# A change to a kernel

A Trainium2 kernel in raw Bass. Each change is traced through the code before it is run; then its result is given, and at the end why.

## The inputs

From the reference program:

~~~python
kernel_name = 'mk_seq_preln_d2_jaxref_r4_0e266a'
~~~

The reference program's inputs, by name, type and shape:

~~~text
L0_attn_x: float32 [1, 4096, 256]
L0_attn_Wk: float32 [64, 256]
L0_attn_Wv: float32 [64, 256]
L0_attn_Wq: float32 [64, 256]
L0_attn_fast_alpha: float32 []
L0_attn_slow_alpha: float32 []
L0_attn_nm_w1: float32 [128, 64]
L0_attn_nm_b1: float32 [128]
L0_attn_nm_w2: float32 [64, 128]
L0_attn_nm_b2: float32 [64]
L0_attn_ir_w1: float32 [64, 256]
L0_attn_ir_b1: float32 [64]
L0_attn_ir_w2: float32 [1, 64]
L0_attn_ir_b2: float32 [1]
L0_attn_pw: float32 [3, 256]
L0_attn_Wo: float32 [256, 64]
L0_attn_norm_w: float32 [64]
L0_ffn_w_router: float32 [256, 8]
L0_ffn_w1: float32 [8, 256, 1024]
L0_ffn_b1: float32 [8, 1024]
L0_ffn_w2: float32 [8, 1024, 256]
L0_ffn_b2: float32 [8, 256]
L1_attn_time_decay: float32 [256]
L1_attn_time_first: float32 [256]
L1_attn_W_tm: float32 [256, 768]
L1_attn_g1: float32 [256]
L1_attn_b1: float32 [256]
L1_attn_tmk: float32 [1, 1, 256]
L1_attn_tmv: float32 [1, 1, 256]
L1_attn_tmr: float32 [1, 1, 256]
L1_attn_W_cm: float32 [256, 1024]
L1_attn_W_cp: float32 [1024, 256]
L1_attn_g2: float32 [256]
L1_attn_b2: float32 [256]
L1_attn_cmk: float32 [1, 1, 256]
L1_attn_cmr: float32 [1, 1, 256]
L1_ffn_w1_w: float32 [1024, 256]
L1_ffn_w1_s: float32 [1024]
L1_ffn_w2_w: float32 [1024, 256]
L1_ffn_w2_s: float32 [1024]
L1_ffn_h1_w: float32 [1024, 1024]
L1_ffn_h1_s: float32 [1024]
L1_ffn_h2_w: float32 [1024, 1024]
L1_ffn_h2_s: float32 [1024]
L1_ffn_w3_w: float32 [256, 1024]
L1_ffn_w3_s: float32 [256]
~~~

## The kernel

This version passes the check below. Parts that the changes do not touch are left out, as marked.

~~~python
import concourse.bass as bass
from concourse import mybir
from contextlib import ExitStack
S, D, DS, HID, NE = 4096, 256, 64, 1024, 8
CH = 128
NC = S // CH
KT = D // 128
BT = 512
NB = S // BT
CPB = BT // CH
PJ = 3 * DS + 3
LOGIT = 0.8472978603872034
# ... lines 13 to 18 stand in the diff
for _n, _r, _c in SW_SIZES:
# ... lines 20 to 23 left out
MT = MT_FULL + MIN_TILES * NE
class Steps:
    def __init__(self, eng, sem):
        self.eng, self.sem, self.done, self.here, self.at = eng, sem, 0, 0, None
# ... lines 28 to 31 left out
        self.at, self.per, self.here = i, per, 0
# ... lines 33 to 35 left out
        self.at, self.here = None, 0
# ... lines 37 to 44 left out
def build(nc, A):
    fp32, f32r, i32, u32 = mybir.dt.float32, mybir.dt.float32r, mybir.dt.int32, mybir.dt.uint32
    ALU, ACT, AX = mybir.AluOpType, mybir.ActivationFunctionType, mybir.AxisListType
    ds = bass.ds
    ctx = ExitStack()
    with ctx:
        def sem(name):
            return ctx.enter_context(nc.semaphore(name))
        psem = ctx.enter_context(ExitStack())
        first_sems = []
        def sem1(name):
            first_sems.append(psem.enter_context(nc.semaphore(name)))
            return first_sems[-1]
        def bank(name):
            return ctx.enter_context(nc.psum_tensor(name, [128, 512], fp32))
        shapes = (("w1", D, HID), ("w2", D, HID), ("h1", HID, HID), ("h2", HID, HID), ("w3", HID, D))
        WORDS = sum(r * c for _, r, c in shapes)
        raw_d = nc.dram_tensor("ffn_copy", (WORDS,), fp32, kind="Internal").ap()
        raw, o = {}, 0
        for n, rows, cols in shapes:
# ... lines 65 to 71 stand in the diff
        def f32(ap):
            return ap.bitcast(fp32)
        ident = sb("ident", [128, 128])
# ... lines 75 to 82 stand in the diff
        sc8 = sb("sc8", [128, 8])
# ... lines 84 to 89 left out
        CK = WORDS // (128 * NC)
        lowb = sb("lowb", [128, CK], i32)
# ... lines 92 to 98 stand in the diff
        SF = sb("SF", [128, NC, 2], to=pz)
        LG = sb("LG", [128, NC, NE], to=pz)
        cnt8 = sb("cnt8", [128, 4, NE], to=pz)
        iota8 = sb("iota8", [128, CPB, NE], to=pz)
        pa = ctx.enter_context(ExitStack())
# ... lines 104 to 115 left out
        mv = sb("mv", [128, NC, 2], to=pa)
# ... lines 117 to 131 left out
        X = st2f[:, 1024:2048].rearrange("p (a b c d n) -> p a b c d n", a=2, b=2, c=2, d=2)
        KR = sb("KR", [128, 2, 2, 2, DS], to=pa)
        L = sb("L", [128, 2, 2, 2, 4, 128], to=pa)
# ... lines 135 to 144 left out
        pick = sb("pick", [128, CPB, NE], to=pa)
# ... lines 146 to 149 left out
        thr_i = sb("thr_i", [128, S // TT], i32, to=pa)
        thr = sb("thr", [128, S // TT], to=pa)
# ... lines 152 to 158 stand in the diff
        ld_x = [sem(f"x_loaded_{n}") for n in range(XL)]
# ... lines 160 to 163 left out
        z_rdy, zp_ps, zT_rdy = sem1("z_ready"), sem1("zT_in_psum"), sem1("zT_ready")
# ... lines 165 to 170 left out
        sq_rdy, sq_done = sem("sqrt_wanted"), sem("sqrt_done")
        kq_rdy, kqt_ps, kqt_rdy = sem1("kq_ready"), sem1("kqT_in_psum"), sem1("kqT_ready")
        g_ps, l_rdy = sem1("gram_in_psum"), sem1("L_ready")
        sq_ps, sq_cp = sem1("square_in_psum"), sem1("square_taken")
        ap_ps, ap_rdy = sem1("LX_in_psum"), sem1("X_ready")
        yt_ps, yt_rdy = sem1("YT_in_psum"), sem1("YT_ready")
        w_ps, w_rdy, f_rdy, pp_ps, pp_rdy = (sem1("Yf_in_psum"), sem1("w_ready"), sem1("state_ready"), sem1("pred_in_psum"), sem1("pred_taken"))
        po_st, gc_ps, gc_rdy, ns_rdy, nst_ps, o_rdy, ot_ps, oT_rdy, wo_ps, x1_rdy = (
# ... lines 179 to 184 stand in the diff
            sem1("logits_taken"), sem1("ranks_taken"), sem1("counts_so_far_ready"))
        z1_rdy, z1_ps, z1T_rdy, lg_ps = (sem1("z1_ready"), sem1("z1T_in_psum"), sem1("z1T_ready"),
                                        sem1("logits_in_psum"))
        rk_rdy, rk_ps, sl_rdy, scat = sem1("mask_ready"), sem1("ranks_in_psum"), sem("slots_ready"), sem("rows_scattered")
        ck_ld, ck_st = [sem(f"check_loaded_{q}") for q in range(2)], sem1("check_taken")
        assert WORDS == NC * 128 * CK
        bulk = sem("weights_copied_and_zeros_stored")
# ... lines 192 to 203 left out
        def _(sp):
            for n in range(XL):
                cs = slice(XP[n], XP[n + 1])
                sp.dma_start(x_tok[:, cs, :], x_tok_d[:, cs, :]).then_inc(ld_x[n], 16)
            sp.dma_start(vec[:, 0:11, :], A["vectors"].rearrange("p (n k) -> p n k", k=KT)).then_inc(v_ld, 16)
            sp.wait_ge(nu_out, NB)
            sp.dma_start(raw_d, A["ffn"]).then_inc(bulk, 16)
            sp.wait_ge(consts, 2)
# ... lines 212 to 218 stand in the diff
        RSTD, RK, RQ, US, P0, P1, P2, UN, QKD, RO, IMP, T0, T1, T2, T3, RST1 = range(16)
        NG_, VE, NM, M1, M2, UB, RKU = IMP, RK, RQ, P0, P1, RSTD, RST1
        EARLY = (NB - 4) * CPB
        first_bank = (4, 1)
        TURNS = NC // 2
        LAST = NB - 1
# ... lines 225 to 284 left out
        def _(dve):
            V = nc.vector
            go = steps.on(dve)
            def blk(b):
                return slice(b * CPB, (b + 1) * CPB)
# ... lines 290 to 298 left out
            def variances_of(cs):
                V.tensor_scalar(small[:, T0, cs], mv[:, cs, 1], 1e-5, None, ALU.add).then_inc(sq_rdy, 1)
            def deviations(cs, group):
                dve.wait_ge(sq_done, group)
# ... lines 303 to 309 stand in the diff
            dve.wait_ge(ld_s, 16)
# ... lines 311 to 518 left out
            bc = lambda a: a.rearrange("p (c o) -> p c o", o=1).broadcast_to([128, CPB, NE])
            three = lambda a: a.rearrange("p (c e) -> p c e", e=NE)
            def take_logits(b):
                dve.wait_ge(lg_ps, b + 1)
                V.tensor_copy(LG[:, blk(b), :], three(B[bank_of(b, "logits")][:, 0:CPB * NE])).then_inc(lg_tk, 1)
# ... lines 524 to 538 stand in the diff
                V.tensor_tensor(rkoh[:, :, :, :], OH[:, blk(b), :, :], rank, ALU.mult).then_inc(rk_tk, 1)
            def places(b):
                dve.wait_ge(rk_tk, b + 1)
                go(V.tensor_reduce(SF[:, blk(b), :], rkoh[:, :, :, :], AX.X, ALU.add))
                V.tensor_copy(slotz[:, blk(b), :], SF[:, blk(b), :]).then_inc(sl_rdy, 1)
                go(V.tensor_reduce(cnt8[:, 0, :], mask[:, :, :].rearrange("p c e -> p e c"), AX.X, ALU.add))
                V.tensor_tensor(seen[:, (b + 1) % 2, :], seen[:, b % 2, :], cnt8[:, 0, :], ALU.add).then_inc(sn_rdy, 1)
                dve.wait_ge(sn_rdy, b + 1)
            def at(u, parity, lag, stage, *args):
                b = block_of(u, parity, lag)
                if b is not None:
                    stage(b, *args)
            def turn(u):
                t, p, deltas, head, tail = u, u % 2, u < TURNS, u + 1 < TURNS, 1 <= u <= TURNS
                if deltas:
                    apply(t, p, 0)
# ... lines 555 to 560 stand in the diff
                    key_sums(LAST - 1)
                    neuron_rows(LAST)
                if deltas:
                    apply(t, p, 1)
                if u == 0:
                    importance(LAST)
                    key_sums(LAST)
                    dve.sem_inc(sq_rdy, 1)
# ... lines 569 to 605 left out
# ... lines 606 to 615 stand in the diff
            for u in range(TURNS):
                turn(u)
            t, b5, b6, b7 = TURNS - 1, LAST - 2, LAST - 1, LAST
# ... lines 619 to 631 left out
            neurons(b7)
            variances(b6)
            norm(b6)
# ... lines 635 to 662 stand in the diff
            go(V.tensor_tensor(over[:, :, :], wide,
                               thr[:, :].rearrange("p (o t) -> p o t", o=1).broadcast_to([128, NE, S // TT]), ALU.is_gt))
            go(V.tensor_reduce(cnt8[:, 3, :], over[:, :, :], AX.X, ALU.add))
# ... lines 666 to 671 left out
        def _(act):
# ... lines 673 to 677 left out
            def roots(n, cs):
                act.wait_ge(sq_rdy, n)
                A_.activation(small[:, T0, cs], small[:, T0, cs], ACT.Sqrt).then_inc(sq_done, 1)
# ... lines 681 to 698 left out
            def blk(b):
                return slice(b * CPB, (b + 1) * CPB)
# ... lines 701 to 757 left out
            def out_root(b):
                act.wait_ge(ro_rdy, b + 1)
                A_.activation(small[:, RO, blk(b)], small[:, RO, blk(b)], ACT.Sqrt).then_inc(ro_d, 1)
            def out_columns(b):
                act.wait_ge(ot_ps, b + 1)
# ... lines 763 to 775 stand in the diff
                act.wait_ge(z1_ps, 2 * b + k + 1)
                if b >= 1 and k == 0:
                    act.wait_ge(lg_ps, b)
                A_.activation(zT[:, 0, k, :], B[bank_of(b, "z")[k]][:, :], ACT.Copy).then_inc(z1T_rdy, 1)
            def at(u, parity, lag, stage, *args):
                b = block_of(u, parity, lag)
                if b is not None:
                    stage(b, *args)
            def turn(u):
# ... lines 785 to 804 left out
                if u == 0:
                    key_roots(6, slice(EARLY, NC))
# ... lines 807 to 812 stand in the diff
# ... lines 813 to 858 left out
            b6, b7 = LAST - 1, LAST
# ... lines 860 to 863 left out
            decays(b7)
            norm_root(b6)
            o_squares(b7)
# ... lines 867 to 883 stand in the diff
# ... lines 884 to 1063 left out
            def at(u, parity, lag, stage, *args):
                b = block_of(u, parity, lag)
                if b is not None:
                    stage(b, *args)
# ... lines 1068 to 1152 left out
        pb = ctx.enter_context(ExitStack())
        KH = HID // 128
        w1_d = A["w1"].rearrange("e (k p) n -> e p k n", p=128)
        w2_d = A["w2"].rearrange("e (k p) n -> e p k n", p=128)
        w1s = [[sb(f"w1_{q}{h}", [128, KT, HID], f32r, to=pb) for h in "hl"] for q in range(2)]
# ... lines 1158 to 1164 stand in the diff
        yt = sb("yt", [128, 2, D], to=pb)
        ew_free, ew_rdy, ex_done = (sem("expert_stage_free"), sem("expert_weights_split"), sem("expert_done"))
        eb_ld, xg_ld, xt_ps, xT_rdy = (sem("expert_biases_loaded"), sem("rows_loaded"), sem("rows_T_in_psum"),
                                       sem("rows_T_split"))
# ... lines 1169 to 1174 stand in the diff
            nc.tensor.matmul(out, a[0], b[0], start=first, stop=False)
            nc.tensor.matmul(out, a[0], b[1], start=False, stop=False)
            return nc.tensor.matmul(out, a[1], b[0], start=False, stop=last)
        def expert_tiles(eng, step):
            for e in range(NE):
                t0 = eng.value_load(tiles0[0:1, e:e + 1], min_val=MIN_TILES * e, max_val=MT - MIN_TILES * (NE - e))
# ... lines 1181 to 1184 left out
        def tile_count(eng):
            return eng.value_load(tiles0[0:1, NE:NE + 1], min_val=MIN_TILES * NE, max_val=MT)
# ... lines 1187 to 1189 left out
        def _(sp):
            sp.dma_start(b1s[:, :], A["b1T"]).then_inc(eb_ld, 16)
            for e in range(NE):
                sp.dma_start(b2s[:, e, :], A["b2"][e:e + 1, :].broadcast_to([128, D])).then_inc(eb_ld, 16)
            def weights(e):
                sp.wait_ge(ew_free, e + 1)
                sp.dma_start(st1[:, :, :], w1_d[e]).then_inc(ew_ld, 16)
# ... lines 1197 to 1202 stand in the diff
            for e in range(NE):
                t0 = sp.value_load(tiles0[0:1, e:e + 1], min_val=MIN_TILES * e, max_val=MT - MIN_TILES * (NE - e))
                own = sp.value_load(own0[0:1, e:e + 1], min_val=MIN_TILES, max_val=S // TT)
# ... lines 1206 to 1208 left out
                with sp.Fori(1, own) as i:
# ... lines 1210 to 1215 stand in the diff
            go = Steps(pool, p_st2)
            scatter(pool, LAST, 2, 2 * CPB)
# ... lines 1218 to 1279 left out
        def _(act):
# ... lines 1281 to 1291 left out
            def step(e, t, before, start):
                for m in range(KH):
# ... lines 1294 to 1296 left out
                    nc.scalar.activation(h32[:, m, :], B[m % 4][:, 0:TT], ACT.Gelu_apprx_tanh,
                                         bias=b1s[:, e * KH + m:e * KH + m + 1]).then_inc(h_act, 1)
# ... lines 1299 to 1301 left out
            total = tile_count(act)
            store(total)
            store(total + 1)
            act.wait_ge(y_out, total * 16 + 32)
            nc.scalar.activation(sc8[:, 0:1], ident[:, 0:1], ACT.Copy)
        @block.vector
        def _(dve):
            V = nc.vector
            dve.sem_inc(h_rdy, 4)
# ... lines 1311 to 1316 stand in the diff
            V.tensor_tensor(w1s[0][1][:, :, :], st1[:, :, :], f32(w1s[0][0][:, :, :]), ALU.subtract).then_inc(ew_rdy, 1)
            go(V.tensor_tensor(cnt8[:, 1, :], cnt8[:, 2, :], cnt8[:, 3, :], ALU.subtract))
            go(V.tensor_scalar(cnt8[:, 1, :], cnt8[:, 1, :], 2.0, float(TT), ALU.add, ALU.mult))
# ... lines 1320 to 1322 left out
            go(V.tensor_reduce(small[:, T0:T0 + 2, :].rearrange("p a c -> p (a c)"), oh, AX.X, ALU.add))
            sf = SF[:, :, :].rearrange("p c n -> p (c n)")
# ... lines 1325 to 1332 stand in the diff
                V.tensor_tensor(xT[1][:, :, :], src, f32(xT[0][:, :, :]), ALU.subtract).then_inc(xT_rdy, 1)
            def y(e, n):
# ... lines 1335 to 1342 stand in the diff
                    dve.wait_ge(h_act, t * KH + (m + 2 + 4))
# ... lines 1344 to 1349 left out
                    V.tensor_copy(hs[0][:, m:m + 2, :], h32[:, m:m + 2, :]).then_inc(h_st, 1)
# ... lines 1351 to 1356 stand in the diff
            dve.wait_ge(w2_rdy, 1)
# ... lines 1358 to 1364 stand in the diff
        psem.close()
        KH = HID // 128
        pw_ = ctx.enter_context(ExitStack())
# ... lines 1368 to 1385 stand in the diff
        byk = lambda a: a.rearrange("(k p) n -> p k n", p=128)
        uw = sb("uw", [128, KT], to=pc)
# ... lines 1388 to 1391 left out
        x2T = sb("x2T", [128, 2, KT, BT], to=pc)
        Z2 = sb("Z2", [128, 2, KT, BT + 1], to=pc)
        a3 = sb("a3", [128, KT, BT], to=pc)
        a3s = [sb(f"a3{h}", [128, KT, BT], f32r, to=pc) for h in "hl"]
        kvr = sb("kvr", [128, 2, 3, KT, BT], to=pc)
        stt_ = sb("wkv_state", [128, 4, KT, BT + 1], to=pc)
        tmp = sb("wkv_tmp", [128, 7, KT, BT], to=pc)
        dg = sb("diagonals", [128, 3 * KT, 128], to=pc)
# ... lines 1400 to 1405 stand in the diff
            sem("statistics_ready"), sem("tokens_ready"), sem("token_buffers_free"), sem("x_T_in_psum"), sem("a3_full"),
            sem("a3_high_part"), sem("a3_split"))
        zt_rdy, xT_cp, km_ps, km_out = sem("z_T_ready"), sem("x_T_ready"), sem("kvr_in_psum"), sem("kvr_taken")
# ... lines 1409 to 1415 stand in the diff
        @block.sync
# ... lines 1417 to 1452 stand in the diff
            go = steps.on(dve)
# ... lines 1454 to 1462 left out
            def projection_weights():
                dve.wait_ge(wt_ld, 32)
                for k in range(KT):
                    last = V.tensor_tensor(wst[:, k, :], wst[:, k, :], tmr_, ALU.mult)
                go(last)
# ... lines 1468 to 1489 stand in the diff
                    last = V.bn_aggr(mv3[:, c, :], st3[:, c, :])
# ... lines 1491 to 1493 left out
                go(V.tensor_tensor(small[:, VE2, cs], small[:, R1, cs], mv3[:, cs, 1], ALU.mult))
                V.tensor_scalar(small[:, VE2, cs], small[:, VE2, cs], 1e-5, None, ALU.add).then_inc(sq_rdy, 1)
# ... lines 1496 to 1503 stand in the diff
                                       ALU.mult).then_inc(st_rdy, 1)
            def low_part(b):
                dve.wait_ge(a3_hi, b + 1)
                V.tensor_tensor(a3s[1][:, :, :], a3[:, :, :], f32(a3s[0][:, :, :]), ALU.subtract).then_inc(a3_rdy, 1)
            def exponents(b):
                K_ = kvr[:, b % 2, 0, :, :]
                carry(MX)
                dve.wait_ge(km_out, b * 3 + 1)
# ... lines 1512 to 1544 left out
            def result(b):
# ... lines 1546 to 1574 stand in the diff
                if b + 1 < NB:
                    exponents(b + 1)
                if b + 3 < NB:
# ... lines 1578 to 1583 stand in the diff
            def diagonals():
                act.wait_ge(q_rdy, 1)
                for i, q_ in enumerate((QMK, QMV, QMR)):
# ... lines 1587 to 1597 stand in the diff
# ... lines 1598 to 1600 left out
                    A_.activation(tk[:, j, 0, :], x_tok[:, c, :], ACT.Identity, bias=small[:, NM2, c:c + 1],
                                  scale=small[:, R2, c:c + 1])
                    A_.activation(tk[:, j, 1, :], x_tok[:, c, :], ACT.Identity, bias=small[:, NM1, c:c + 1],
                                  scale=small[:, R1, c:c + 1]).then_inc(tk_rdy, 1)
            def inner(b):
# ... lines 1606 to 1608 left out
                for k in range(KT):
                    last = A_.activation(a3[:, k, :], B[4 + k][:, :], ACT.Identity, bias=vec[:, B1, k:k + 1],
                                         scale=vec[:, G1, k:k + 1])
                last.then_inc(a3_f, 1)
                act.wait_ge(a3_f, b + 1)
                A_.activation(a3s[0][:, :, :], a3[:, :, :], ACT.Copy).then_inc(a3_hi, 1)
            def columns(b):
# ... lines 1616 to 1621 stand in the diff
                    A_.activation(Z2[:, p, k, 1:BT + 1], B[2 + k][:, :], ACT.Copy)
                if b >= 1:
                    last = A_.activation(Z2[:, p, :, 0:1], Z2[:, 1 - p, :, BT:BT + 1], ACT.Copy)
                else:
                    last = A_.activation(sc8[:, 4:5], sc8[:, 3:4], ACT.Copy)
                last.then_inc(zt_rdy, 1)
                act.wait_ge(xt_ps2, b + 1)
# ... lines 1629 to 1640 stand in the diff
                    last = A_.activation(kvr[:, b % 2, 2, k, :], B[k][:, :], ACT.Sigmoid)
                last.then_inc(km_out, 1)
            def exps(b):
# ... lines 1644 to 1647 left out
                A_.activation(tmp[:, 1, :, :], tmp[:, 1, :, :], ACT.Exp).then_inc(e_exp, 1)
            def logs(b):
                act.wait_ge(sm_rdy, b + 1)
                A_.activation(tmp[:, 0, :, :], stt_[:, SM, :, 1:BT + 1], ACT.Ln, bias=epsv[:, 0:1]).then_inc(ln_d, 1)
            def weights(b):
                act.wait_ge(mn_rdy, b + 1)
                A_.activation(tmp[:, 4, :, :], tmp[:, 4, :, :], ACT.Exp, scale=-1.0)
                A_.activation(tmp[:, 3, :, :], tmp[:, 3, :, :], ACT.Exp).then_inc(mn_exp, 1)
            def shares(b):
# ... lines 1657 to 1672 stand in the diff
                if b + 1 < NB:
                    columns(b + 1)
# ... lines 1675 to 1687 stand in the diff
# ... lines 1688 to 1739 left out
        KH = HID // 128
# ... lines 1741 to 2299 left out
    arrays, A = {}, {}
    for name, a in layout(inputs).items():
        arrays[f"in_{name}_dram"] = a
        A[name] = nc.dram_tensor(f"in_{name}_dram", a.shape, _mybir.dt.from_np(a.dtype), kind="ExternalInput").ap()
# ... lines 2304 to 2307 left out
~~~

## The check

Each version is built for the chip and then run in the instruction-level simulator with its race detector on. The run must end, and the outputs must be finite and agree with the reference within bounds. A version can fail by a data race, a semaphore race, a deadlock, NaN or inf, wrong values, a read of memory that it has not written, or a refusal by the build. The simulator fills memory that was never written with NaN and refuses most reads of bytes that still belong to an earlier tile.

## Change 1, to the kernel above

~~~diff
--- before.py
+++ after.py
@@ -13,6 +13,8 @@
 LEVELS = 7
 TT = 256
 MIN_TILES = 2
+ZW = D + 3
+DG, GL, WHO = D, D + 1, D + 2
 SW_SIZES = (("nm1T", DS, 2 * DS), ("nm2T", 2 * DS, DS), ("ir2T", 2 * DS, 1), ("ir_b1", 2 * DS, 1), ("b_nm1", 2 * DS, 1), ("b_nm2", DS, 1),
             ("wroT", 128, KT * 8), ("woT", 2 * DS, D), ("normw", 2 * DS, 1))
 SW, SWC = [], 0
@@ -65,7 +67,7 @@
             raw[n] = raw_d[o:o + rows * cols].rearrange("(r c) -> r c", c=cols)
             o += rows * cols
         x_tok_d = A["x"].rearrange("o (c p) d -> p (o c) d", p=CH)
-        z1_d = nc.dram_tensor("z1_by_expert", (NE * S, D), fp32, kind="Internal").ap()
+        z1_d = nc.dram_tensor("z1_by_expert", (NE * S, ZW), fp32, kind="Internal").ap()
         ym_d = nc.dram_tensor("moe_sorted", ((MT + 2) * TT, D), fp32, kind="Internal").ap()
         def sb(name, shape, dt=fp32, to=None):
             return (to or ctx).enter_context(nc.sbuf_tensor(name, shape, dt))
@@ -75,8 +77,6 @@
         one_m = sb("one_m", [128, 128])
         slotz = sb("slotz", [128, NC, 2], i32)
         sloty = sb("sloty", [128, NC, 2], i32)
-        gate1 = sb("gate1", [128, NC])
-        gate2 = sb("gate2", [128, NC])
         tiles0 = sb("tiles0", [1, NE + 1], i32)
         own0 = sb("own0", [1, NE], i32)
         small = sb("small", [128, 16, NC])
@@ -92,7 +92,7 @@
         px = ctx.enter_context(ExitStack())
         x_tok = sb("x_tok", [128, NC, D], to=px)
         pz = ctx.enter_context(ExitStack())
-        Z1 = sb("Z1", [128, NC, 256], to=pz)
+        Z1 = sb("Z1", [128, NC, ZW], to=pz)
         st1 = sb("st1", [128, KT, HID], to=pz)
         st2 = sb("st2", [128, HID // 128, D], to=pz)
         OH = sb("OH", [128, NC, 2, NE], to=pz)
@@ -152,7 +152,8 @@
         over = sb("over", [128, NE, S // TT], to=pa)
         tri = sb("tri", [128, 128], to=pa)
         ckb = sb("ckb", [128, 2, CK], i32, to=pa)
-        zero = sb("zero", [128, 4 * D], to=pa)
+        zero = sb("zero", [128, 4 * ZW], to=pa)
+        ge = sb("ge", [128, CPB * NE + 3 * CPB], to=pa)
         B = [bank(f"bank{i}") for i in range(8)]
         XL = 4
         XP = (0, CPB, 2 * CPB, 4 * CPB, NC)
@@ -179,6 +180,7 @@
             sem1("partial_output_steps"), sem1("gate_columns_in_psum"), sem1("gate_columns_taken"), sem1("ns_ready"),
             sem1("ns_back_in_psum"), sem1("o_ready"), sem1("oT_in_psum"), sem1("oT_ready"), sem1("attn_out_in_psum"),
             sem1("x1_ready"))
+        ge_rdy, ge_d = sem1("gate_exponents_ready"), sem1("gate_exponentials_done")
         vq_rdy, ng_rdy, os_rdy, ro_rdy, ro_d, ve_rdy, ve_d, nm_rdy, lg_tk, rk_tk, sn_rdy = (
             sem1("v_squares_ready"), sem1("neuron_gates_ready"), sem1("o_squares_ready"), sem1("o_mean_square_ready"),
             sem1("o_root_done"), sem1("x1_variance_ready"), sem1("x1_root_done"), sem1("x1_scales_ready"),
@@ -212,7 +214,7 @@
             for d_, a0, a1 in fills:
                 v = d_.rearrange("(a p r) d -> a p (r d)", p=128, r=4)
                 for a in range(a0, a1):
-                    sp.dma_start(v[a], zero[:, :]).then_inc(bulk, 16)
+                    sp.dma_start(v[a], zero[:, 0:v.shape[2]]).then_inc(bulk, 16)
             sp.wait_ge(pp_ps, NC)
             sp.dma_start(st1[:, :, :], A["w1"].rearrange("e (k p) n -> e p k n", p=128)[0]).then_inc(ew_ld, 16)
             sp.dma_start(st2[:, :, :], A["w2"].rearrange("e (k p) n -> e p k n", p=128)[0]).then_inc(ew_ld, 16)
@@ -303,7 +305,7 @@
                 go(V.reciprocal(small[:, RSTD, cs], small[:, T0, cs]))
             def z_rows(b):
                 for c in range(b * CPB, (b + 1) * CPB):
-                    last = V.tensor_scalar(Z1[:, c, :], x_tok[:, c, :], mv[:, c, 0:1], small[:, RSTD, c:c + 1],
+                    last = V.tensor_scalar(Z1[:, c, 0:D], x_tok[:, c, :], mv[:, c, 0:1], small[:, RSTD, c:c + 1],
                                            ALU.subtract, ALU.mult)
                 last.then_inc(z_rdy, 1)
             V.memset(lowb[:, :], 0).then_inc(ck_st, 2)
@@ -524,15 +526,26 @@
                 dve.wait_ge(lg_tk, b + 1)
             def choose(b, n):
                 src, m_ = ((LG[:, blk(b), :], M1), (lg2[:, :, :], M2))[n]
+                which = (Z1[:, blk(b), WHO], small[:, UN, blk(b)])[n]
                 go(V.tensor_reduce(small[:, m_, blk(b)], src, AX.X, ALU.max))
+                if n == 1:
+                    V.tensor_tensor(ge[:, GS], small[:, M2, blk(b)], small[:, M1, blk(b)], ALU.subtract).then_inc(ge_rdy, 1)
                 go(V.tensor_tensor(pick[:, :, :], src, bc(small[:, m_, blk(b)]), ALU.is_equal))
                 go(V.scalar_tensor_tensor(pick[:, :, :], pick[:, :, :], -64.0, iota8[:, :, :], ALU.mult, ALU.add))
-                go(V.tensor_reduce(small[:, UN, blk(b)], pick[:, :, :], AX.X, ALU.min))
-                go(V.tensor_tensor(OH[:, blk(b), n, :], pick[:, :, :], bc(small[:, UN, blk(b)]), ALU.is_equal))
+                go(V.tensor_reduce(which, pick[:, :, :], AX.X, ALU.min))
+                go(V.tensor_tensor(OH[:, blk(b), n, :], pick[:, :, :], bc(which), ALU.is_equal))
                 if n == 0:
+                    V.tensor_tensor(three(ge[:, GA]), src, bc(small[:, M1, blk(b)]), ALU.subtract)
                     go(V.scalar_tensor_tensor(lg2[:, :, :], OH[:, blk(b), 0, :], -3e38, LG[:, blk(b), :], ALU.mult, ALU.add))
                 else:
                     V.tensor_tensor(mask[:, :, :], OH[:, blk(b), 0, :], OH[:, blk(b), 1, :], ALU.add).then_inc(rk_rdy, 1)
+            GA, GS, GD, GF = slice(0, CPB * NE), *(slice(CPB * (NE + n), CPB * (NE + n + 1)) for n in range(3))
+            def gates(b):
+                dve.wait_ge(ge_d, b + 1)
+                go(V.tensor_reduce(ge[:, GD], three(ge[:, GA]), AX.X, ALU.add))
+                go(V.reciprocal(ge[:, GF], ge[:, GD]))
+                go(V.tensor_tensor(Z1[:, blk(b), GL], ge[:, GF], ge[:, GS], ALU.mult))
+                go(V.tensor_tensor(Z1[:, blk(b), DG], ge[:, GF], Z1[:, blk(b), GL], ALU.subtract))
             def take_ranks(b):
                 dve.wait_ge(rk_ps, b + 1)
                 rank = B[bank_of(b, "ranks")][:, 64:64 + CPB * NE].rearrange("p (c o e) -> p c o e", o=1, e=NE).broadcast_to([128, CPB, 2, NE])
@@ -555,6 +568,7 @@
                     fold_words(t, 0)
                 at(u, 0, 6, take_logits)
                 at(u, 0, 6, choose, 0)
+                at(u, 1, 7, gates)
                 at(u, 1, 7, take_ranks)
                 at(u, 1, 5, variances)
                 if u == 0:
@@ -606,10 +620,6 @@
                 at(u, 0, 2, neuron_gates)
                 at(u, 0, 4, stats)
                 at(u, 1, 3, mean_squares)
-            def exponents_of_gates():
-                every = small[:, M1, :].rearrange("p (c o) -> p c o", o=1).broadcast_to([128, NC, NE])
-                V.tensor_tensor(small[:, M2, :], small[:, M2, :], small[:, M1, :], ALU.subtract)
-                V.tensor_tensor(LG[:, :, :], LG[:, :, :], every, ALU.subtract).then_inc(sq_rdy, 1)
             go(V.tensor_scalar(seen[:, 0, :], iota8[:, 0, :], float(S // 128), None, ALU.mult))
             for j in range(2):
                 masks(0, 0, j, first_bank[j])
@@ -635,28 +645,26 @@
             outputs(b7)
             take_ranks(b5)
             mean_squares(b7)
-            places(b5)
             out_scale(b7)
             residual(b7, 0)
             residual(b7, 1)
             stats(b7)
+            gates(b5)
+            places(b5)
             variances(b7)
             norm(b7)
             take_logits(b6)
             choose(b6, 0)
             choose(b6, 1)
+            gates(b6)
             take_ranks(b6)
             places(b6)
             take_logits(b7)
             choose(b7, 0)
             choose(b7, 1)
-            exponents_of_gates()
+            gates(b7)
             take_ranks(b7)
             places(b7)
-            dve.wait_ge(sq_done, 8)
-            go(V.tensor_reduce(small[:, T2, :], LG[:, :, :], AX.X, ALU.add))
-            go(V.reciprocal(gate1[:, :], small[:, T2, :]))
-            V.tensor_tensor(gate2[:, :], gate1[:, :], small[:, M2, :], ALU.mult)
             dve.wait_ge(rk_ps, NB + 1)
             go(V.scalar_tensor_tensor(cnt8[:, 0, :], iota8[:, 0, :], -float(S), B[7][:, 0:NE], ALU.mult, ALU.add))
             wide = cnt8[:, 0, :].rearrange("p (e o) -> p e o", o=1).broadcast_to([128, NE, S // TT])
@@ -763,13 +771,17 @@
                 if b >= 1:
                     act.wait_ge(wo_ps, 2 * b)
                 A_.activation(oT2, B[bank_of(b, "o")][:, 0:256].rearrange("p (q n) -> p q n", q=2), ACT.Copy).then_inc(oT_rdy, 1)
+            def gate_exponentials(b):
+                act.wait_ge(ge_rdy, b + 1)
+                n = CPB * (NE + 1)
+                A_.activation(ge[:, 0:n], ge[:, 0:n], ACT.Exp).then_inc(ge_d, 1)
             def norm_root(b):
                 act.wait_ge(ve_rdy, b + 1)
                 A_.activation(small[:, VE, blk(b)], small[:, VE, blk(b)], ACT.Sqrt).then_inc(ve_d, 1)
             def rows(b, h):
                 act.wait_ge(nm_rdy, b + 1)
                 for c in range(b * CPB + 2 * h, b * CPB + 2 * h + 2):
-                    last = A_.activation(Z1[:, c, :], x_tok[:, c, :], ACT.Identity, bias=small[:, NM, c:c + 1],
+                    last = A_.activation(Z1[:, c, 0:D], x_tok[:, c, :], ACT.Identity, bias=small[:, NM, c:c + 1],
                                          scale=small[:, RST1, c:c + 1])
                 last.then_inc(z1_rdy, 1)
             def columns(b, k):
@@ -807,6 +819,7 @@
                 if deltas:
                     square(t, p, 3)
                 at(u, 1, 5, rows, 1)
+                at(u, 0, 6, gate_exponentials)
                 if u == 0:
                     act.wait_ge(sq_rdy, 7)
                     A_.activation(small[:, P0:P0 + 3, :], small[:, P0:P0 + 3, :], ACT.Exp).then_inc(sq_done, 1)
@@ -867,17 +880,18 @@
             rows(b6, 0)
             out_root(b7)
             out_columns(b7)
+            gate_exponentials(LAST - 2)
             rows(b6, 1)
             for k in range(KT):
                 columns(b6, k)
+            A_.activation(sc8[:, 5:6], sc8[:, 3:4], ACT.Sqrt)
             norm_root(b7)
             for h in range(2):
                 rows(b7, h)
             for k in range(KT):
                 columns(b7, k)
-            act.wait_ge(sq_rdy, 8)
-            A_.activation(small[:, M2, :], small[:, M2, :], ACT.Exp)
-            A_.activation(LG[:, :, :], LG[:, :, :], ACT.Exp).then_inc(sq_done, 1)
+            gate_exponentials(b6)
+            gate_exponentials(b7)
         @block.tensor
         def _(pe):
             T = nc.tensor
@@ -1158,7 +1172,8 @@
         w2s = [[sb(f"w2_{q}{h}", [128, KH, D], f32r, to=pb) for h in "hl"] for q in range(2)]
         b1s = sb("b1s", [128, NE * KH], to=pb)
         b2s = sb("b2s", [128, NE, D], to=pb)
-        xg = sb("xg", [128, 2, D], to=pb)
+        xg = sb("xg", [128, 2, ZW], to=pb)
+        raw_g, own_g, sum_g = sb("raw_gates", [128, 2, 3], to=pb), sb("own_gates", [128, 2, 2], to=pb), sb("sum_gates", [128, 2], to=pb)
         xT = [sb(f"xT{h}", [128, KT, TT], f32r, to=pb) for h in "hl"]
         h32 = sb("h32", [128, KH, TT], to=pb)
         hs = [sb(f"hs{h}", [128, KH, TT], f32r, to=pb) for h in "hl"]
@@ -1169,6 +1184,7 @@
         up_ps, h_act, h_rdy, dn_ps, y_rdy, y_out = (sem("up_in_psum"), sem("gelu_done"), sem("h_split"),
                                                     sem("down_in_psum"), sem("y_ready"), sem("y_stored"))
         hs_free = sem("h_pair_read")
+        rg_tk, g_st, yb_rdy = sem("raw_gates_taken"), sem("gate_steps"), sem("y_with_bias")
         wh_rdy, w2_rdy = sem("first_weights_high"), sem("first_w2_split")
         p_st2, x_st, h_st = sem("weights_hi_done"), sem("rows_hi_done"), sem("h_hi_done")
         def mm3(out, a, b, first, last):
@@ -1197,6 +1213,7 @@
                 sp.dma_start(st2[:, :, :], w2_d[e]).then_inc(ew_ld, 16)
             def rows(e, t0, i):
                 sp.wait_ge(xt_ps, t0 + i + 1)
+                sp.wait_ge(rg_tk, t0 + i + 1)
                 sp.dma_start(xg[:, :, :], z1_d[ds(i * TT + e * S, TT), :].rearrange("(j p) d -> p j d", p=128))\
                   .then_inc(xg_ld, 16)
             sp.wait_ge(scat, 16 * 2 * NC)
@@ -1210,6 +1227,7 @@
                     rows(e, t0, i)
             total = tile_count(sp)
             sp.wait_ge(xt_ps, total + 1)
+            sp.wait_ge(rg_tk, total + 1)
             sp.dma_start(xg[:, :, :], z1_d[0:TT, :].rearrange("(j p) d -> p j d", p=128)).then_inc(xg_ld, 16)
         @block.gpsimd
         def _(pool):
@@ -1311,6 +1329,7 @@
             V.memset(yt[:, :, :], 0.0).then_inc(y_rdy, 4)
             dve.sem_inc(dn_ps, 2)
             dve.sem_inc(ew_free, 1)
+            dve.sem_inc(rg_tk, 1)
             go = steps.on(dve)
             dve.wait_ge(ew_ld, 32)
             dve.wait_ge(wh_rdy, 1)
@@ -1325,8 +1344,16 @@
             go(V.tensor_tensor(sf, sf, small[:, T0:T0 + 2, :].rearrange("p a c -> p (a c)"), ALU.add))
             go(V.tensor_copy(sloty[:, :, :].rearrange("p c n -> p (c n)"), sf))
             dve.wait_ge(eb_ld, 16 * (NE + 1))
+            def gate_of(e, t):
+                dve.wait_ge(rg_tk, t + 2)
+                V.scalar_tensor_tensor(sum_g[:, :], raw_g[:, :, WHO - D], float(e - 64), raw_g[:, :, DG - D], ALU.is_equal,
+                                       ALU.mult).then_inc(g_st, 1)
+                dve.wait_ge(g_st, t * 3 + 1)
+                V.tensor_tensor(own_g[:, 1, :], sum_g[:, :], raw_g[:, :, GL - D], ALU.add).then_inc(g_st, 1)
+                dve.wait_ge(g_st, t * 3 + 2)
             def rows_split(n):
                 dve.wait_ge(xt_ps, n + 2)
+                V.tensor_copy(raw_g[:, :, :], xg[:, :, D:ZW]).then_inc(rg_tk, 1)
                 src = B[4][:, :].rearrange("p (k n) -> p k n", k=KT)
                 V.tensor_copy(xT[0][:, :, :], src).then_inc(x_st, 1)
                 dve.wait_ge(x_st, n + 1)
@@ -1335,8 +1362,17 @@
                 dve.wait_ge(y_out, n * 16 + 16)
                 for j in range(2):
                     dve.wait_ge(dn_ps, n * 2 + (j + 1))
-                    V.tensor_tensor(yt[:, j, :], B[5 + j][:, 0:D], b2s[:, e, :], ALU.add).then_inc(y_rdy, 1)
+                    V.tensor_tensor(yt[:, j, :], B[5 + j][:, 0:D], b2s[:, e, :], ALU.add).then_inc(yb_rdy, 1)
+            def y_gated(n):
+                dve.wait_ge(yb_rdy, n * 2)
+                for j in range(2):
+                    V.tensor_scalar(yt[:, j, :], yt[:, j, :], own_g[:, 0, j:j + 1], None, ALU.mult).then_inc(y_rdy, 1)
+            def hand_on(t):
+                dve.wait_ge(y_rdy, t * 2 + 4)
+                V.tensor_copy(own_g[:, 0, :], own_g[:, 1, :]).then_inc(g_st, 1)
+                dve.wait_ge(g_st, t * 3 + 3)
             def step(e, t, before, start):
+                gate_of(e, t)
                 rows_split(t + 1)
                 for m in range(0, KH, 2):
                     i = m // 2
@@ -1351,6 +1387,9 @@
                     dve.wait_ge(h_st, t * 4 + (i + 1))
                     V.tensor_tensor(hs[1][:, m:m + 2, :], h32[:, m:m + 2, :], f32(hs[0][:, m:m + 2, :]),
                                     ALU.subtract).then_inc(h_rdy, 1)
+                if not start:
+                    y_gated(t)
+                hand_on(t)
             rows_split(0)
             dve.wait_ge(wh_rdy, 2)
             V.tensor_tensor(w2s[0][1][:, :, :], st2[:, :, :], f32(w2s[0][0][:, :, :]), ALU.subtract).then_inc(w2_rdy, 1)
@@ -1358,7 +1397,9 @@
             dve.wait_ge(ew_rdy, 1)
             dve.sem_inc(ew_free, 1)
             expert_tiles(dve, step)
-            y(NE - 1, tile_count(dve))
+            total = tile_count(dve)
+            y(NE - 1, total)
+            y_gated(total)
         pblk.close()
         pb.close()
         pz.close()
@@ -1368,18 +1409,13 @@
         wcm = [pw_.enter_context(nc.sbuf_tensor(f"wcm{h}", [128, KT, HID], f32r, side="right")) for h in "hl"]
         wcp = [pw_.enter_context(nc.sbuf_tensor(f"wcp{h}", [128, KH, D], f32r, side="right")) for h in "hl"]
         pc = ctx.enter_context(ExitStack())
-        cst = sb("cst", [128, KT * HID], to=pc)
-        NG = 4
-        g1 = sb("g1", [128, NG, D], to=pc)
-        g2 = sb("g2", [128, NG, D], to=pc)
-        x2_rdy = sem("x2_ready")
-        g_ld = [sem(f"gathered_{i}") for i in range(2 * NG)]
-        early = cst[:, :].rearrange("p (n c d) -> p n c d", n=2, c=NG)
-        def slot(c):
-            return (early[:, 0, c - NG, :], early[:, 1, c - NG, :]) if NG <= c < 2 * NG else (g1[:, c % NG, :], g2[:, c % NG, :])
-        def landed(c):
-            return (g_ld[c], 32) if c < 2 * NG else (g_ld[c % NG], 32 * (c // NG))
-        cw_ld, cw_hi, cw_rdy = (sem("channel_weights_loaded"), sem("channel_weights_high"), sem("channel_weights_split"))
+        NG = 8
+        g_ld = [sem(f"row_sums_{i}") for i in range(NG)]
+        def landed(c, n):
+            return g_ld[c % NG], 32 * (c // NG) + 16 * (n + 1)
+        cw_ld, cw_hi, cw_rdy = ([sem(f"channel_weights_loaded_{n}") for n in range(2)], sem("channel_weights_high"),
+                                sem("channel_weights_split"))
+        x2_out, sx_out, lr_d = [sem(f"x2_stored_{q}") for q in range(2)], sem("residual_sum_stored"), sem("root_logs_done")
         xa_d = nc.dram_tensor("after_time_mix", (D, S), fp32, kind="Internal").ap()
         sx_d = nc.dram_tensor("residual_sum", (D, S), fp32, kind="Internal").ap()
         x3_d = nc.dram_tensor("x3_T", (D, S), fp32, kind="Internal").ap()
@@ -1400,6 +1436,7 @@
         flat_ = lambda a: a.rearrange("p a k n -> p (a k n)")
         wst = flat_(tmp[:, 5:7, :, :])[:, 0:KT * 3 * D].rearrange("p (k n) -> p k n", k=KT)
         tmr_ = flat_(tmp[:, 0:1, :, :])[:, 0:3 * D]
+        cst = [flat_(tmp[:, 3 - 2 * n:5 - 2 * n, :, :]) for n in range(2)]
         wt_ld, q_rdy, wts_rdy, dg_rdy = (sem("w_tm_loaded"), sem("vector_complements"),
                                                sem("w_tm_split"), sem("diagonals_ready"))
         st_rdy, tk_rdy, tk_free, xt_ps2, a3_f, a3_hi, a3_rdy = (
@@ -1409,7 +1446,7 @@
         e_rdy, e_exp, sm_rdy, ln_d, mn_rdy, mn_exp, sg_d, xa_rdy, xa_out = (
             sem("exponents_ready"), sem("exponentials_done"), sem("sums_ready"), sem("logs_done"), sem("differences_ready"),
             sem("weights_done"), sem("share_done"), sem("xa_ready"), sem("xa_stored"))
-        SQ = 8
+        SQ = 7
         pblk = ctx.enter_context(ExitStack())
         block = pblk.enter_context(nc.Block(no_gpsimd_drain=True))
         MX, SM, LS, AV = range(4)
@@ -1417,36 +1454,42 @@
         def _(sp):
             sp.dma_start(wst, byk(A["W_tm"])).then_inc(wt_ld, 16)
             sp.dma_start(tmr_, A["tm"].rearrange("(o n) -> o n", o=1).broadcast_to([128, 3 * D])).then_inc(wt_ld, 16)
-            with sp.Fori(0, NB) as b:
+            sp.dma_start(cst[0].rearrange("p (k n) -> p k n", k=KT), byk(A["W_cm"])).then_inc(cw_ld[0], 16)
+            sp.dma_start(cst[1].rearrange("p (k n) -> p k n", k=KH), A["W_cp"].rearrange("(k p) n -> p k n", p=128)).then_inc(cw_ld[1], 16)
+            def store_x2(b):
+                sp.wait_ge(xT_cp, b + 1)
+                sp.dma_start(byk(sx_d)[:, :, b * BT:(b + 1) * BT], x2T[:, b % 2, :, :]).then_inc(x2_out[b % 2], 16)
+            store_x2(0)
+            for b in range(NB):
+                if b + 1 < NB:
+                    store_x2(b + 1)
                 sp.wait_ge(xa_rdy, b + 1)
-                sp.dma_start(byk(xa_d)[:, :, ds(b * BT, BT)], tmp[:, 5, :, :]).then_inc(xa_out, 16)
-                sp.dma_start(byk(sx_d)[:, :, ds(b * BT, BT)], tmp[:, 6, :, :]).then_inc(xa_out, 16)
-            sp.wait_ge(xa_out, 32 * NB)
+                sp.dma_start(byk(xa_d)[:, :, b * BT:(b + 1) * BT], tmp[:, 5, :, :]).then_inc(xa_out, 16)
+            sp.wait_ge(xa_out, 16 * NB)
+            sp.wait_ge(sx_out, 16 * NB)
         @block.gpsimd
         def _(pool):
             P = nc.gpsimd
-            def gather(c):
-                for n, g in enumerate(slot(c)):
-                    pool.indirect_dma_start(g, None, ym_d,
-                                            bass.IndirectOffsetOnAxis(sloty[:, c, n:n + 1].bitcast(u32), 0)).then_inc(landed(c)[0], 16)
-            for c in range(2 * NG):
-                gather(c)
-            for c in range(2 * NG, NC):
-                pool.wait_ge(x2_rdy, c - 2 * NG + 1 if c < 3 * NG else c - NG + 1)
-                if c == 3 * NG:
-                    pool.dma_start(cst[:, :].rearrange("p (k n) -> p k n", k=KT), byk(A["W_cm"])).then_inc(cw_ld, 16)
-                gather(c)
-            for n, w in enumerate((wcm, wcp)):
-                pool.wait_ge(cw_ld, 16 * (n + 1))
-                flat = [a[:, :, :].rearrange("p k n -> p (k n)") for a in w]
-                P.tensor_copy(flat[0], cst[:, :]).then_inc(cw_hi, 1)
-                pool.wait_ge(cw_hi, n + 1)
-                P.tensor_tensor(flat[1], cst[:, :], f32(flat[0]), ALU.subtract).then_inc(cw_rdy, 1)
-                pool.wait_ge(cw_rdy, n + 1)
-                if n == 0:
-                    pool.dma_start(cst[:, :].rearrange("p (k n) -> p k n", k=KH),
-                                   A["W_cp"].rearrange("(k p) n -> p k n", p=128)).then_inc(cw_ld, 16)
-        VE1, R1, VE2, R2, NM1, NM2 = 0, 1, 2, 3, 4, 5
+            def gathers(b):
+                for n in range(2):
+                    for c in range(b * CPB, (b + 1) * CPB):
+                        if n == 1:
+                            pool.wait_ge(*landed(c, 0))
+                        elif c >= NG:
+                            pool.wait_ge(*landed(c - NG, 1))
+                        pool.indirect_dma_start(x_tok[:, c, :], None, ym_d, bass.IndirectOffsetOnAxis(sloty[:, c, n:n + 1].bitcast(u32), 0),
+                                                compute_op=ALU.add).then_inc(landed(c, n)[0], 16)
+            def add_to_sum(b):
+                pool.wait_ge(x2_out[b % 2], 16 * (b // 2 + 1))
+                pool.wait_ge(xa_rdy, b + 1)
+                pool.dma_start(byk(sx_d)[:, :, b * BT:(b + 1) * BT], tmp[:, 5, :, :], accum_op=ALU.add).then_inc(sx_out, 16)
+            for b in range(NB - 2):
+                gathers(b)
+            for b in range(NB):
+                add_to_sum(b)
+                if b < 2:
+                    gathers(NB - 2 + b)
+        VE1, VE2, R1, R2, NM1, NM2 = 0, 1, 2, 3, 4, 5
         @block.vector
         def _(dve):
             V = nc.vector
@@ -1468,22 +1511,14 @@
                 go(V.tensor_copy(wtm[0][:, :, :], wst))
                 V.tensor_tensor(wtm[1][:, :, :], wst, f32(wtm[0][:, :, :]), ALU.subtract).then_inc(wts_rdy, 1)
             plane = lambda n: tmp[:, n, :, :]
-            E0, E1, SG, F1, F2, YA, YX = (plane(n) for n in range(7))
+            E0, E1, SG, F1, F2, YA = (plane(n) for n in range(6))
             prev, now = lambda n: stt_[:, n, :, 0:BT], lambda n: stt_[:, n, :, 1:BT + 1]
             def carry(n):
                 go(V.tensor_copy(stt_[:, n, :, 0:1], stt_[:, n, :, BT:BT + 1]))
             def variances(b):
                 cs = slice(b * CPB, (b + 1) * CPB)
                 for c in range(b * CPB, (b + 1) * CPB):
-                    dve.wait_ge(*landed(c))
-                    last = V.scalar_tensor_tensor(x_tok[:, c, :], slot(c)[0], gate1[:, c:c + 1], x_tok[:, c, :],
-                                                  ALU.mult, ALU.add)
-                go(last)
-                for c in range(b * CPB, (b + 1) * CPB):
-                    V.scalar_tensor_tensor(x_tok[:, c, :], slot(c)[1], gate2[:, c:c + 1], x_tok[:, c, :],
-                                           ALU.mult, ALU.add).then_inc(x2_rdy, 1)
-                dve.wait_ge(x2_rdy, (b + 1) * CPB)
-                for c in range(b * CPB, (b + 1) * CPB):
+                    dve.wait_ge(*landed(c, 1))
                     last = V.bn_stats(st3[:, c, :], x_tok[:, c, :])
                 go(last)
                 for c in range(b * CPB, (b + 1) * CPB):
@@ -1496,8 +1531,6 @@
             def scales(b):
                 cs = slice(b * CPB, (b + 1) * CPB)
                 dve.wait_ge(sq_done, SQ + b + 1)
-                go(V.reciprocal(small[:, R1, cs], small[:, VE1, cs]))
-                go(V.reciprocal(small[:, R2, cs], small[:, VE2, cs]))
                 go(V.tensor_tensor(small[:, R2, cs], small[:, R2, cs], small[:, R1, cs], ALU.mult))
                 V.scalar_tensor_tensor(small[:, NM1, cs], mv3[:, cs, 0], -1.0, small[:, R1, cs], ALU.mult, ALU.mult)
                 V.scalar_tensor_tensor(small[:, NM2, cs], mv3[:, cs, 0], -1.0, small[:, R2, cs], ALU.mult,
@@ -1546,29 +1579,35 @@
                 p = b % 2
                 V_, R_ = (kvr[:, p, n, :, :] for n in (1, 2))
                 if b >= 1:
-                    dve.wait_ge(xa_out, 32 * b)
+                    dve.wait_ge(xa_out, 16 * b)
+                    dve.wait_ge(sx_out, 16 * b)
                 go(V.tensor_tensor(YA, prev(AV), V_, ALU.subtract))
                 dve.wait_ge(sg_d, b + 1)
                 go(V.tensor_tensor(YA, YA, SG, ALU.mult))
                 go(V.tensor_tensor(YA, YA, V_, ALU.add))
                 dve.wait_ge(km_out, b * 3 + 3)
                 go(V.tensor_tensor(YA, YA, R_, ALU.mult))
-                go(V.tensor_tensor(YA, YA, Z2[:, p, :, 1:BT + 1], ALU.add))
-                dve.wait_ge(xT_cp, b + 1)
-                V.tensor_tensor(YX, YA, x2T[:, p, :, :], ALU.add).then_inc(xa_rdy, 1)
+                V.tensor_tensor(YA, YA, Z2[:, p, :, 1:BT + 1], ALU.add).then_inc(xa_rdy, 1)
+            def low_weights(n):
+                dve.wait_ge(cw_hi, n + 1)
+                w = (wcm, wcp)[n]
+                hi, lo = (a[:, :, :].rearrange("p k n -> p (k n)") for a in w)
+                V.tensor_tensor(lo, cst[n], f32(hi), ALU.subtract).then_inc(cw_rdy, 1)
+            projection_weights()
+            low_weights(0)
             variances(0)
             scales(0)
-            projection_weights()
+            low_weights(1)
+            dve.wait_ge(cw_rdy, 2)
+            low_part(0)
             variances(1)
-            low_part(0)
             scales(1)
             variances(2)
             exponents(0)
             scales(2)
+            low_part(1)
             for b in range(NB):
                 sums(b)
-                if b + 1 < NB:
-                    low_part(b + 1)
                 if b + 3 < NB:
                     variances(b + 3)
                 differences(b)
@@ -1578,6 +1617,8 @@
                     scales(b + 3)
                 values(b)
                 result(b)
+                if b + 2 < NB:
+                    low_part(b + 2)
         @block.scalar
         def _(act):
             A_ = nc.scalar
@@ -1587,11 +1628,17 @@
                     for k in range(KT):
                         last = A_.activation(dg[:, i * KT + k, :], ident[:, :], ACT.Copy, scale=vec[:, q_, k:k + 1])
                 last.then_inc(dg_rdy, 1)
-            def roots(b):
+            def high_weights(n):
+                act.wait_ge(cw_ld[n], 16)
+                A_.activation((wcm, wcp)[n][0][:, :, :].rearrange("p k n -> p (k n)"), cst[n], ACT.Copy).then_inc(cw_hi, 1)
+            def root_logs(b):
                 act.wait_ge(sq_rdy, SQ + b + 1)
                 cs = slice(b * CPB, (b + 1) * CPB)
-                A_.activation(small[:, VE1, cs], small[:, VE1, cs], ACT.Sqrt)
-                A_.activation(small[:, VE2, cs], small[:, VE2, cs], ACT.Sqrt).then_inc(sq_done, 1)
+                A_.activation(small[:, VE1:VE2 + 1, cs], small[:, VE1:VE2 + 1, cs], ACT.Ln).then_inc(lr_d, 1)
+            def roots(b):
+                cs = slice(b * CPB, (b + 1) * CPB)
+                act.wait_ge(lr_d, b + 1)
+                A_.activation(small[:, R1:R2 + 1, cs], small[:, VE1:VE2 + 1, cs], ACT.Exp, scale=-0.5).then_inc(sq_done, 1)
             def tokens(b):
                 act.wait_ge(st_rdy, b + 1)
                 for j in range(CPB):
@@ -1616,6 +1663,7 @@
                 p = b % 2
                 if b >= 2:
                     act.wait_ge(xa_rdy, b - 1)
+                    act.wait_ge(x2_out[b % 2], 16 * (b // 2))
                 for k in range(KT):
                     if b == 0:
                         A_.activation(Z2[:, 0, k, 0:1], B[2 + k][:, 0:1], ACT.Copy)
@@ -1629,12 +1677,11 @@
                 for k in range(KT):
                     last = A_.activation(x2T[:, p, k, :], B[k][:, :], ACT.Copy)
                 last.then_inc(xT_cp, 1)
-            def keys_values(b):
-                for i, o in ((0, 6), (1, 4)):
-                    act.wait_ge(km_ps, b * 3 + (i + 1))
-                    for k in range(KT):
-                        last = A_.activation(kvr[:, b % 2, i, k, :], B[o + k][:, :], ACT.Copy)
-                    last.then_inc(km_out, 1)
+            def taken(b, i):
+                act.wait_ge(km_ps, b * 3 + (i + 1))
+                for k in range(KT):
+                    last = A_.activation(kvr[:, b % 2, i, k, :], B[(6, 4)[i] + k][:, :], ACT.Copy)
+                last.then_inc(km_out, 1)
             def gates(b):
                 act.wait_ge(km_ps, b * 3 + 3)
                 for k in range(KT):
@@ -1657,16 +1704,22 @@
                 for k in range(KT):
                     last = A_.activation(tmp[:, 2, k, :], tmp[:, 2, k, :], ACT.Sigmoid, bias=uw[:, k:k + 1])
                 last.then_inc(sg_d, 1)
+            high_weights(0)
+            diagonals()
+            root_logs(0)
             roots(0)
             tokens(0)
             inner(0)
-            diagonals()
+            high_weights(1)
+            columns(0)
+            root_logs(1)
             roots(1)
-            columns(0)
             tokens(1)
+            taken(0, 0)
+            root_logs(2)
             roots(2)
-            keys_values(0)
             exps(0)
+            taken(0, 1)
             gates(0)
             inner(1)
             for b in range(NB):
@@ -1675,13 +1728,16 @@
                 logs(b)
                 if b + 2 < NB:
                     tokens(b + 2)
+                if b + 3 < NB:
+                    root_logs(b + 3)
                 if b + 1 < NB:
-                    keys_values(b + 1)
+                    taken(b + 1, 0)
                 if b + 3 < NB:
                     roots(b + 3)
                 weights(b)
                 if b + 1 < NB:
                     exps(b + 1)
+                    taken(b + 1, 1)
                 shares(b)
                 if b + 1 < NB:
                     gates(b + 1)
~~~

### Trace

**Step 1. Inventory, in diff order.**
- Constants ZW=259, DG=256, GL=257, WHO=258.
- `z1_d` and `Z1` rows widen to ZW. `gate1` and `gate2` go. `zero` becomes 4*ZW, and `ge` [128,44] is new.
- `ge_rdy` and `ge_d` are new. The zero fill is sliced by `v.shape[2]`. `z_rows` and `rows` write 0:D.
- `choose` writes WHO into `Z1`; `gates` is new; `exponents_of_gates` and its use of `sq_rdy`/`sq_done` 8 go. `places(b5)` moves later.
- ACT gains `gate_exponentials` and a dummy Sqrt into `sc8[:, 5:6]`.
- Expert phase: `xg` is wider; `raw_g`, `own_g`, `sum_g`, `rg_tk`, `g_st`, `yb_rdy` are new, and y is gated.
- Time-mix phase: gathers accumulate into `x_tok`. `cst` lies in `tmp` planes, and weight splitting moves to ACT and DVE. `x2T` goes to `sx_d`, with an accumulating add of YA. Roots become Ln and Exp. SQ=7. The stage order changes.

**Step 2. Shapes of the fill.** For `z1_d`, r=4 gives 4*259=1036 words, the width of `zero`. For `ym_d` it gives 1024, and `zero[:, 0:1024]` fits. `Z1` grows by 32*3*4=384 B, `ge` takes 176 B, `zero` adds 48 B, and the two removed gates free 256 B. This growth is small and the total cannot be formed.

**Step 3. Gate arithmetic.** `choose(b,0)` leaves index−64 in WHO, since pick = −64 + iota where equal. GA = logits − M1 covers columns 0:32, and GS = M2−M1 covers 32:36. ACT takes exp over n=4*9=36 columns. GD 36:40 and GF 40:44 end exactly at 44. GL = e/sum and DG = 1/sum − GL. In the expert phase, `(WHO == e-64)*DG + GL` gives 1/sum for the first choice and GL for the second. A zero-filled row has WHO=0, never equal to −64..−57, so its gate is 0. The values match the old gates.

**Step 4. Is the single `ge` safe?** DVE writes GA without an own wait, but `ge_rdy` rides on the later GS write in the strict FIFO. ACT waits `ge_rdy >= b+1`, and `gates` waits `ge_d >= b+1`. Block 0: choose 0 at turn 6, gates at turn 7, next choose at turn 8. Block 4: turns 14 and 15. In the tail, gates(b5) precedes choose(b6,0), and gates(b6) precedes choose(b7,0). Each read of `ge` in `gates` is inside `go`. ACT serves b5, b6, b7 explicitly, as `at(u,0,6)` ends at block 4. The turn line holding choose(b,1) is left out; since take_ranks at lag 7 needs its `rk_rdy`, and gates sits just before take_ranks, it precedes gates.

**Step 5. Can the tail lock?** DVE gates(b5) needs ACT past `out_columns(b7)`, which needs o(b7). `outputs(b7)` precedes gates(b5), so it is fed. `norm_root(b7)` needs variances(b7), after gates(b5), and ACT reaches it after gate_exponentials(5). `places(b5)` still precedes choose(b6,1), which overwrites `mask`. Ranks of b6 also need choose(b6,1), so an `sn_rdy` arriving later withholds nothing earlier from them.

**Step 6. Is Z1 complete before the scatter?** The scatter code is left out. `sl_rdy` comes from `places`, which follows gates everywhere printed. The final DG write is waited for by `go`. ACT's `rows` touches 0:D only, disjoint from DVE's three columns.

**Step 7. The dropped count.** `sq_rdy` and `sq_done` each lose increment 8. The next block uses SQ=7, and its waits are SQ+b+1, so both counts agree. The dummy Sqrt reads `sc8[:, 3:4]`; its initial write is left out. Its output column 5 is within 8.

**Step 8. Reuse of `xg` and `raw_g`.** `rg_tk` starts at 1. rows_split(0) makes it 2, and gate_of(0) waits t+2=2. The load of tile 1 waits `rg_tk` 2 and `xt_ps` 2, so DVE's read of `xg` is done. The last, dummy load waits total+1, given by rows_split(total−1). gate_of(t) waits `g_st` 3t+2 before rows_split(t+1) overwrites `raw_g`.

**Step 9. Gating one tile late.** y(…,1) gives `yb_rdy` 2, and y_gated(1) waits 2. `y_rdy` starts at 4; y_gated(1) makes it 6; hand_on(1) waits 6. hand_on(0) waits 4. `own_g[:,0]` at y_gated(t) holds tile t−1, which is the tile y added its bias to. The final y_gated(total) uses hand_on(total−1). Does the later `y_rdy` stall ACT's store? The final wait total*16+32 implies total+2 stores. The initial 4 covers stores 0 and 1, so store 2 needs y_gated(1), made in DVE step 1. The store body is left out; these counts give no cycle.

**Step 10. Accumulating gathers.** For one `x_tok[:, c]`, n=1 waits `landed(c,0)`: c=0 at 16, c=8 at 48, c=31 at 112. Chunk 8's first gather waits 32. DVE waits `landed(c,1)`, 32 for c=0 and 128 for c=31. The Trainium skill's DMA page warns that an accumulate beside another access of the same bytes loses data unless the earlier semaphore is waited for; here it is, on the Pool queue as accumulation requires.

**Step 11. `sx_d`.** store_x2(b) lands in `x2_out[b%2]`, and the add waits 16*(b//2+1) plus `xa_rdy`. columns(2) waits `x2_out[0] >= 16` before rewriting x2T. result(b) waits `xa_out` and `sx_out` 16b before touching YA. Pool order: gathers 0..5, add 0, gathers 6, add 1, gathers 7. DVE needs gathers 6 at variances(6) in trip 3, after result(0), so there is no cycle. SP stores x2 of b+1 first, needing columns(b+1), which ACT does at the start of trip b.

**Step 12. `cst` over `tmp`.** cst[0] is planes 3–4, cst[1] planes 1–2, each 2048 words; `wst` holds 5–6 and `tmr_` plane 0. These are disjoint. exponents(0) comes after `wait_ge(cw_rdy, 2)`, itself after both `cw_hi`, so no reader is left.

**Step 13. New order in time mix.** ACT high_weights(0) frees DVE low_weights(0), then variances(0), root_logs(0), scales(0), tokens(0), inner(0), high_weights(1), low_weights(1), low_part(0). Then taken(0,0) feeds exponents(0) before roots(2) and scales(2). low_part(1) needs inner(1), which ACT reaches after exps(0), taken(0,1), gates(0). In trip b, taken(b+1,0) needs low_part(b+1), done one trip earlier. The last is low_part(7) at b=5. `R1:R2+1` are indices 2:4, and exp(−0.5 ln v) replaces the sqrt and reciprocal; `lr_d` orders the two ACT steps.

**Step 14. Weighing.** No printed line yields a fault. The riskiest new access is the paired accumulation into `x_tok`, closed by `pool.wait_ge(*landed(c, 0))` and DVE's `landed(c, 1)`. Residual risk lies in left-out turn bodies, where ACT's exponentials could meet a cycle, and in space. The forecast is a pass.

Verdict before the run: it passes the check (chance of passing: 77 in 100).

### Result

The version passed the check. It also gave the right result on a Trainium2 chip.

## Why change 1 passed

A near version failed with a semaphore race:

~~~text
SemaphoreRace: SP (I-13274) increments semaphore 222:x2_stored from 16 to 32 and is not ordered after Pool (I-13492)'s wait for it >= 16, which can be met by SP (I-13272) (incremented it to 16) and also by this update: on hardware the wait may pass after either.
~~~

From that version to this one:

~~~diff
--- before.py
+++ after.py
@@ -1416,5 +1416,5 @@
         cw_ld, cw_hi, cw_rdy = ([sem(f"channel_weights_loaded_{n}") for n in range(2)], sem("channel_weights_high"),
                                 sem("channel_weights_split"))
-        x2_out, sx_out, lr_d = sem("x2_stored"), sem("residual_sum_stored"), sem("root_logs_done")
+        x2_out, sx_out, lr_d = [sem(f"x2_stored_{q}") for q in range(2)], sem("residual_sum_stored"), sem("root_logs_done")
         xa_d = nc.dram_tensor("after_time_mix", (D, S), fp32, kind="Internal").ap()
         sx_d = nc.dram_tensor("residual_sum", (D, S), fp32, kind="Internal").ap()
@@ -1459,5 +1459,5 @@
             def store_x2(b):
                 sp.wait_ge(xT_cp, b + 1)
-                sp.dma_start(byk(sx_d)[:, :, b * BT:(b + 1) * BT], x2T[:, b % 2, :, :]).then_inc(x2_out, 16)
+                sp.dma_start(byk(sx_d)[:, :, b * BT:(b + 1) * BT], x2T[:, b % 2, :, :]).then_inc(x2_out[b % 2], 16)
             store_x2(0)
             for b in range(NB):
@@ -1481,5 +1481,5 @@
                                                 compute_op=ALU.add).then_inc(landed(c, n)[0], 16)
             def add_to_sum(b):
-                pool.wait_ge(x2_out, 16 * (b + 1))
+                pool.wait_ge(x2_out[b % 2], 16 * (b // 2 + 1))
                 pool.wait_ge(xa_rdy, b + 1)
                 pool.dma_start(byk(sx_d)[:, :, b * BT:(b + 1) * BT], tmp[:, 5, :, :], accum_op=ALU.add).then_inc(sx_out, 16)
@@ -1664,5 +1664,5 @@
                 if b >= 2:
                     act.wait_ge(xa_rdy, b - 1)
-                    act.wait_ge(x2_out, 16 * (b - 1))
+                    act.wait_ge(x2_out[b % 2], 16 * (b // 2))
                 for k in range(KT):
                     if b == 0:
~~~

The easiest place to break was the storing of `x2T`. SP issues `store_x2(0)` and then `store_x2(1)` before any `xa_rdy` wait, so two stores can be in flight at once.

In the near version both incremented one `x2_out`. Pool's wait for >= 16 is the one in `add_to_sum(0)`, since `16 * (b + 1)` is 16 only for b = 0. The message says that I-13272 (to 16) or I-13274 (16 to 32) can meet it. The accumulate into `sx_d` could then start before store 0 had landed.

The deciding rule is in the message and in the Trainium skill's DMA page: a DMA's +16 arrives in parts from several engines, and two in-flight DMAs sharing a semaphore can fill each other's count.

`then_inc(x2_out[b % 2], 16)` separates the neighbours. Stores 0 and 2 still share one, but store 2 waits `xT_cp` 3. That comes after `columns(2)`, whose `act.wait_ge(x2_out[b % 2], 16 * (b // 2))` demands 16 on semaphore 0. Only store 0 can supply it, so Pool's >= 16 always means that store 0 landed.

No printed line holds store 2 behind Pool's own wait. The protection is the chain between the increments, and that is enough: an increment that a wait did not count is safe when it is ordered after the increments that the wait counted.

The trace in hindsight. The forecast was right. Step 11 decided it: its counts 16*(b//2+1) and `x2_out[0] >= 16` recount correctly, but it tested landing and reuse, and never asked whether a neighbouring store could meet Pool's wait. Step 10's counts 16, 48, 112, 32 and 128 hold as well. Steps 4, 6, 7 and 9 rested partly on left-out lines: `block_of` and the `choose(b, 1)` call, the scatter, the initial write of `sc8[:, 3:4]`, the store body. The pass settles the doubts about space and about a cycle among the turns for this version; the chip run gave the right result too.

To carry over. When DMA stores from alternating buffers are issued ahead of their consumer, check for each wait which stores it counts, and name what keeps every later increment on its semaphore behind that wait or behind the full landing of those stores.
